# A change to a kernel

A Trainium2 kernel in raw Bass for eight cores. Each change is traced through the code before it is run; then its result is given, and at the end why.

## The inputs

The reference program's inputs, by name, type and shape, before any split over the cores:

~~~text
x: float32 [8, 512, 512]
condB_theta: float32 [8]
condB_phi: float32 [8]
itok_B_34_63: int32 [8]
fside_Bx16xSxS_0: float32 [8, 16, 512, 512]
itok_B_0_15: int32 [8]
condB_dt: float32 [8]
mask_Bx1xSxS_bk0: bool [8, 1, 512, 512]
L1_cond_W_ada: float32 [512, 1024]
L1_cond_b_ada: float32 [1024]
L1_cond_Wq: float32 [512, 512]
L1_cond_bq: float32 [512]
L1_cond_Wk: float32 [512, 512]
L1_cond_bk: float32 [512]
L1_cond_Wv: float32 [512, 512]
L1_cond_bv: float32 [512]
L1_cond_Wo: float32 [512, 512]
L1_cond_bo: float32 [512]
L1_cond_W1: float32 [512, 2048]
L1_cond_b1: float32 [2048]
L1_cond_W2: float32 [2048, 512]
L1_cond_b2: float32 [512]
L1_cond_g2: float32 [512]
L1_cond_beta2: float32 [512]
L2_cond_down_W: float32 [128, 512]
L2_cond_down_b: float32 [128]
L2_cond_up_W: float32 [512, 128]
L2_cond_up_b: float32 [512]
L2_cond_expert_W: float32 [16, 128, 128]
L2_cond_expert_b: float32 [16, 128]
L2_cond_domain_emb: float32 [16, 128]
L2_cond_ln_gamma: float32 [512]
L2_cond_ln_beta: float32 [512]
L3_cond_A_grid: float32 [2, 512, 512]
L3_cond_B_grid: float32 [3, 512, 512]
~~~

## The kernel

This version passes the check below. Parts that the changes do not touch are left out, as marked.

~~~python
import math
from contextlib import ExitStack
import concourse.bass as bass
import concourse.mybir as mybir
from concourse.alu_op_type import AluOpType as ALU
ACT = mybir.ActivationFunctionType
F32 = mybir.dt.float32
F32R = mybir.dt.float32r
BF16 = mybir.dt.bfloat16
I32 = mybir.dt.int32
U8 = mybir.dt.uint8
P = 128
S = 512
D = 512
T = S // P
DT = D // P
HEADS = 16
DH = D // HEADS
GH = P // DH
GROUPS = HEADS // GH
STEPS = GROUPS * T
UNITS = STEPS * GH
# ... lines 23 to 25 left out
FQ = FT // QUARTERS
# ... lines 27 to 38 left out
COL_BK = COL_BQ + GROUPS
COL_DOWN_B = COL_BK + GROUPS
# ... lines 41 to 47 left out
ROW_BV, ROW_BO, ROW_G2, ROW_BETA2 = range(4)
# ... lines 49 to 54 left out
EDGE_ROWS = 2 * LAST
ORDER = (0, LAST, 1, 2)
ENDS = (1, 2, LAST, 0)
JOB_X, JOB_Q0, JOB_K0 = 0, T, T + 1
JOB_V = T + 4
JOB_QK = JOB_V + T
OUTPUT_GROUPS = [range(GROUPS // 2), range(GROUPS // 2, GROUPS - 1), range(GROUPS - 1, GROUPS)]
EARLY_STAGES = len(OUTPUT_GROUPS) - 1
# ... lines 63 to 74 stand in the diff
    if g == 1:
        return range(which - 1, which)
    first = g * T * GH - 23 + 7 * which
    return range(first, first + 4)
def slot_taken(g, which):
    return slot_project(g, which)[-1] + 1
def slot_oa(stage, j):
    if stage == 0:
        return slot_taken(GROUPS - 1, 1) + 1 + (len(OUTPUT_GROUPS[0]) + 1) * j + j // 3
    return (OUTPUT_GROUPS[stage][-1] + 1) * T * GH + 2 + GH * j
# ... lines 85 to 91 stand in the diff
    return JOB_QK + 2 * (g - 2) if g >= 2 else JOB_Q0 + 2 * g
def job_k(g):
    return job_q(g) + 1
def by_rows(array):
# ... lines 96 to 102 left out
def three(hi_lo_left, hi_lo_right):
    return [(hi_lo_left[i], hi_lo_right[j]) for i, j in HI_LO]
class Shared:
    def __init__(self, nc, ctx):
        def sb(name, shape, dt=F32):
            return ctx.enter_context(nc.sbuf_tensor(name, shape, dt))
        def sem(name):
            return ctx.enter_context(nc.semaphore(name))
# ... lines 111 to 125 left out
        self.banks = [ctx.enter_context(nc.psum_tensor(f"shared{i}", [P, 512], F32)) for i in range(SCORE_BANKS)]
    def slot(self, n, part, tiles=DT):
        size = DT * D
        return self.weights[:, n, part * size:(part + 1) * size].rearrange("p (t n) -> p t n", t=tiles)
# ... lines 130 to 132 left out
def attention(nc, a, shared, h):
    with ExitStack() as ctx:
        def sb(name, shape, dt=F32, at=ctx):
            return at.enter_context(nc.sbuf_tensor("at_" + name, shape, dt))
        def sem(name):
            return ctx.enter_context(nc.semaphore("at_" + name))
        def bank(name):
            return ctx.enter_context(nc.psum_tensor("at_" + name, [P, 512], F32))
        ident, x1, raw = shared.ident, shared.x1, shared.raw
# ... lines 142 to 164 stand in the diff
        minus_mean, offset = sb("minus_mean", [P, T]), sb("offset", [P, T])
# ... lines 166 to 180 stand in the diff
        neg_max, sums, spoilt, recip = ([sb(f"{n}{i}", [P, GH]) for i in range(2)]
                                        for n in ("neg_max", "sums", "spoilt", "recip"))
# ... lines 183 to 192 stand in the diff
        norm_rows_in = sem("norm_rows_in")
        ada_in = [sem(f"ada_in{i}") for i in range(DT)]
        raw_in = [sem(f"raw_in{i}") for i in range(3)]
        x_in, mask_landed = [sem(f"x_in{i}") for i in range(2)], sem("mask_landed")
        bias_landed = [sem(f"bias_landed{i}") for i in range(SLOTS)]
# ... lines 198 to 200 left out
        stats_made, rstd_chain, rstd_made, x_ready = sem("stats_made"), sem("rstd_chain"), sem("rstd_made"), sem("x_ready")
        residual_made, residual_chain, residual_scaled = sem("residual_made"), sem("residual_chain"), sem("residual_scaled")
        means_negated, offset_made = sem("means_negated"), sem("offset_made")
        unshifted_made, values_rounded = sem("unshifted_made"), sem("values_rounded")
# ... lines 205 to 225 stand in the diff
        def load_bias(engine, s):
            g, t, slot = s // T, s % T, s % SLOTS
            engine.dma_start(probs[:, slot * GH:(slot + 1) * GH, :],
                             bias_tiles[g * GH:(g + 1) * GH, t].rearrange("h p k -> p h k")).then_inc(bias_landed[slot], 16)
        def bias_seen(engine, s):
            engine.wait_ge(bias_landed[s % SLOTS], 16 * (s // SLOTS + 1))
        def job_bank(n):
# ... lines 233 to 263 stand in the diff
                sp.dma_start(shared.columns[:, :], a["columns"]).then_inc(trig_in, 16)
                sp.dma_start(ada_row[:, :], a["L1_cond_b_ada"].rearrange("(o n) -> o n", o=1)).then_inc(row_in, 16)
                for i in range(2):
                    sp.dma_start(x1[:, i * HX:(i + 1) * HX, :], by_rows(a["x"])[:, i * HX:(i + 1) * HX, :]).then_inc(x_in[i], 16)
# ... lines 268 to 272 left out
                sp.dma_start(raw_q, by_tiles("L1_cond_Wq")).then_inc(raw_in[0], 16)
                sp.dma_start(mask_in[:, :, :], by_rows(a["mask"])).then_inc(mask_landed, 16)
                sp.dma_start(raw_v, by_tiles("L1_cond_Wv")).then_inc(raw_in[2], 16)
                def load_w1(q):
# ... lines 277 to 303 stand in the diff
            def _(pool):
                g_ = nc.gpsimd
                identity(nc, pool, shared.padded, ident, zeroed).then_inc(shared.ident_made, 1)
                g_.memset(shared.power[:, :], -0.5).then_inc(shared.ident_made, 1)
                g_.memset(shared.eps[:, :], EPS).then_inc(shared.ident_made, 1)
                def inverse_deviation(n):
                    t = n % T
                    pool.wait_ge(stats_made, 2 * n + 2)
                    g_.tensor_tensor(rstd[:, t:t + 1], moments[:, t, 1:2], shared.eps[:, :], ALU.add).then_inc(rstd_chain, 1)
                    pool.wait_ge(rstd_chain, n + 1)
                    g_.tensor_tensor(rstd[:, t:t + 1], rstd[:, t:t + 1], shared.power[:, :], ALU.pow).then_inc(rstd_made, 1)
                def masked(u):
# ... lines 316 to 318 left out
                    g_.tensor_tensor(tile, tile, masked_add[:, s % T, :], ALU.add).then_inc(bias_masked, 1)
# ... lines 320 to 330 left out
                for t in range(T):
                    pool.wait_ge(residual_scaled, t + 1)
                    g_.tensor_tensor(x1[:, t, :], x1[:, t, :], bo, ALU.add).then_inc(residual_made, 1)
                pool.wait_ge(mask_made, 1)
                for u in ON_POOL:
# ... lines 336 to 342 left out
            def _(dve):
# ... lines 344 to 359 left out
                for c in range(2):
                    then(v.tensor_scalar(turns[:, c, :], angle[:, c, :], 1 / (2 * math.pi), 0.25 * c, ALU.mult, ALU.add))
                then(v.tensor_scalar(turns[:, :, :], turns[:, :, :], ROUND, None, ALU.add))
                then(v.tensor_scalar(turns[:, :, :], turns[:, :, :], ROUND, None, ALU.subtract))
                for part in (TWO_PI_A, TWO_PI_B, TWO_PI_C):
                    then(v.scalar_tensor_tensor(angle[:, :, :], turns[:, :, :], -part, angle[:, :, :], ALU.mult, ALU.add))
                then(v.tensor_scalar(angle[:, 1, :], angle[:, 1, :], math.pi / 2, None, ALU.add))
                v.tensor_scalar(angle[:, :, :], angle[:, :, :], PI_IN, -PI_IN, ALU.min, ALU.max).then_inc(waved, 1)
                then(v.tensor_scalar(bq[:, :], bq_raw, DH ** -0.5, None, ALU.mult))
                dve.wait_ge(row_in, 16)
                v.tensor_scalar(ada_row[:, 0:D], ada_row[:, 0:D], 1.0, None, ALU.add).then_inc(ones_made, 1)
                dve.wait_ge(shared.ident_made, 3)
                v.tensor_copy(ident_bf[:, :], ident[:, :]).then_inc(consts, 1)
                def rotate(i):
                    half = slice(i * HX, (i + 1) * HX)
                    for c in range(2):
# ... lines 376 to 378 left out
                        v.scalar_tensor_tensor(first, first, cos, rot[:, 0, c, half, :], ALU.mult, ALU.add).then_inc(rotated, 1)
# ... lines 380 to 392 left out
                def take_columns():
                    for c, row in enumerate((scale_row, shift_row)):
                        dve.wait_ge(cond_made, c + 1)
                        v.tensor_tensor(diagonal[:, c, :, :], row[:, :].rearrange("p (n t) -> p t n", t=DT),
                                        ident[:, :].rearrange("p (o n) -> p o n", o=1).to_broadcast([P, DT, P]), ALU.mult).then_inc(cond_chain, 1)
                    for c in range(2):
                        dve.wait_ge(cond_chain, c + 1)
                        v.tensor_reduce(cond_cols[:, c * DT:(c + 1) * DT], diagonal[:, c, :, :],
                                        mybir.AxisListType.X, ALU.add).then_inc(cond_taken, 1)
                    dve.wait_ge(cond_taken, 2)
                def in_order(row):
                    return row.rearrange("p (f c) -> p f c", c=4)
                def scale_residual(t):
                    if t == 0:
                        dve.wait_ge(job_taken, JOB_X + DT)
# ... lines 408 to 410 left out
                    v.tensor_tensor(x1[:, t, :], unshifted[:, t, :], shift_row[:, :], ALU.add).then_inc(residual_scaled, 1)
                def take_rest(job, nth, lo, hi, bias=None):
                    dve.wait_ge(rounded, nth)
                    source = in_shape(job_bank(job), lo)
                    if bias is None:
                        v.tensor_tensor(lo, source, hi.bitcast(F32), ALU.subtract).then_inc(hid_taken if job in JOB_H else job_taken, 1)
                    else:
                        v.scalar_tensor_tensor(lo, source, bias, hi.bitcast(F32), ALU.add, ALU.subtract).then_inc(job_taken, 1)
                def rest_q(g):
                    take_rest(job_q(g), T + 2 * g + 1, q_parts(g)[1], q_parts(g)[0], bq[:, g:g + 1])
                def rest_k(g):
                    take_rest(job_k(g), T + 2 * g + 2, k_parts(g)[1], k_parts(g)[0], bk[:, g:g + 1])
                def columns_of(part, j):
                    return part[:, :, j * P:(j + 1) * P]
                take_columns()
                for t in range(DT):
# ... lines 427 to 430 left out
                    v.tensor_scalar(xt[1][:, t, :], unshifted[:, t, :], cond_cols[:, DT + t:DT + t + 1], None, ALU.add).then_inc(job_taken, 1)
                dve.wait_ge(weights_rounded, QUERIES_ROUNDED)
                v.scalar_tensor_tensor(wq[1], raw_q, DH ** -0.5, wq[0].bitcast(F32), ALU.mult, ALU.subtract).then_inc(queries_split, 1)
# ... lines 434 to 437 left out
                def take_v(t):
                    if t == 0:
                        dve.wait_ge(rows_in, 16)
                    dve.wait_ge(job_filled, JOB_V + t + 1)
# ... lines 442 to 454 stand in the diff
                    dve.wait_ge(probs_turned, u + 1)
                    if s >= 2:
                        dve.wait_ge(ctx_ready, s - 1)
                    v.tensor_copy(probs_t[s % 2][:, head, :, :].rearrange("p t k -> p (t k)"),
                                  ps_p[u % 2][:, :]).then_inc(turned_taken[u % 2], 1)
                def spoil(s):
                    dve.wait_ge(scores_biased, GH * (s + 1))
                    v.tensor_scalar(spoilt[s % 2][:, :], neg_max[s % 2][:, :], 1.0e10, 0.0, ALU.mult, ALU.mult).then_inc(recip_made, 1)
                def invert(s):
                    dve.wait_ge(probs_ready, GH * (s + 1))
# ... lines 465 to 467 left out
                def join_spoilt(s):
                    dve.wait_ge(recip_made, 2 * s + 2)
                    v.tensor_tensor(recip[s % 2][:, :], recip[s % 2][:, :], spoilt[s % 2][:, :], ALU.add).then_inc(recip_ready, 1)
                def take_ctx(s):
                    g, t = s // T, s % T
                    dve.wait_ge(recip_copied, s + 1)
                    v.tensor_tensor(ctx_t[:, g, t * P:(t + 1) * P], ps_ctx[s % 2], recip_b[s % 2][:, :],
                                    ALU.mult).then_inc(ctx_taken, 1)
                def round_w1(q, t):
                    if t == 0:
                        last = (JOB_V + T - 1, job_q(GROUPS - 1), job_k(GROUPS - 1), job_k(GROUPS - 1))[q]
# ... lines 479 to 481 left out
                def new_x1_a(stage, j):
# ... lines 483 to 485 left out
                    else:
                        dve.wait_ge(job_taken, n - T + 1)
                    dve.wait_ge(job_filled, n + 1)
                    v.tensor_tensor(x1[:, j, :], job_bank(n)[:, :], x1[:, j, :], ALU.add).then_inc(job_taken, 1)
                def new_x1(j):
                    dve.wait_ge(job_taken, JOB_OA + T * (EARLY_STAGES - 1) + j + 1)
                    dve.wait_ge(job_filled, JOB_O[j] + 1)
                    v.tensor_tensor(x1[:, j, :], job_bank(JOB_O[j])[:, :], x1[:, j, :], ALU.add).then_inc(job_taken, 1)
                    dve.wait_ge(job_taken, JOB_O[j] + 1)
# ... lines 495 to 497 left out
                def scale_normal(j):
                    dve.wait_ge(stats_made, 2 * (T + j) + 2)
                    if j == 0:
                        dve.wait_ge(norm_rows_in, 16)
                        dve.wait_ge(probs_turned, UNITS)
                    v.scalar_tensor_tensor(normed[j], x1[:, j, :], moments[:, j, 0:1], g2,
                                           ALU.subtract, ALU.mult).then_inc(hid_scaled, 1)
                def rest_h(j):
                    take_rest(JOB_H[j], T + 2 * GROUPS + j + 1, columns_of(h[1], j), columns_of(h[0], j))
                last_steps = UNITS + TAKE + 2
                for t in range(last_steps):
                    if t < UNITS:
# ... lines 510 to 513 left out
                    if 0 <= t - TAKE < UNITS and (t - TAKE) % GH in DVE_HEADS:
                        take_turned(t - TAKE)
                    step = t // GH - 1
                    if t % GH == 0 and 1 <= step <= STEPS:
                        join_spoilt(step - 1)
                    if t % GH == 0 and 0 <= step < STEPS:
                        spoil(step)
                    if t % GH == GH - 1 and 0 <= step < STEPS:
                        invert(step)
                    for g in range(1, GROUPS):
# ... lines 524 to 529 left out
                    if t >= TAKE_CTX and (t - TAKE_CTX) % GH == 0 and (t - TAKE_CTX) // GH < STEPS:
                        take_ctx((t - TAKE_CTX) // GH)
                    for q, at in enumerate(W1_AT):
                        if 0 <= t - at - 1 < DT and q not in W1_ON_POOL:
                            rest_w1(dve, nc.vector, q, [t - at - 1])
                        if 0 <= t - at < DT:
                            round_w1(q, t - at)
# ... lines 537 to 540 left out
                    for j in range(T - 1):
                        if t == slot_o(j) + 1 and t < UNITS + 2:
# ... lines 543 to 545 left out
                take_ctx(STEPS - 1)
# ... lines 547 to 554 left out
            def _(act):
                def round_job(job, out, bias=0.0):
                    if job in JOB_H:
                        act.wait_ge(hid_filled, JOB_H.index(job) + 1)
                    else:
                        act.wait_ge(job_filled, job + 1)
                    source = in_shape(job_bank(job), out)
# ... lines 562 to 572 stand in the diff
                    act.wait_ge(scores_biased, u + 1)
                    tile = probs[:, u % RING, :]
                    nc.scalar.activation(tile, tile, ACT.Exp, scale=-1.0, bias=neg_max[s % 2][:, head:head + 1],
                                         accum_out=sums[s % 2][:, head:head + 1]).then_inc(probs_ready, 1)
                def take_turned(u):
                    s, head = u // GH, u % GH
                    act.wait_ge(probs_turned, u + 1)
                    if s >= 2:
                        act.wait_ge(ctx_ready, s - 1)
                    nc.scalar.copy(probs_t[s % 2][:, head, :, :].rearrange("p t k -> p (t k)"),
                                   ps_p[u % 2][:, :]).then_inc(turned_taken[u % 2], 1)
                def copy_recip(s):
                    act.wait_ge(recip_spread, s + 1)
                    if s >= 2:
                        act.wait_ge(ctx_taken, s - 1)
                    nc.scalar.copy(recip_b[s % 2][:, :], ps_recip[s % 2]).then_inc(recip_copied, 1)
# ... lines 589 to 592 left out
                def turn_x(i):
                    half = slice(i * HX, (i + 1) * HX)
# ... lines 595 to 618 left out
                round_weights(raw_in[0], raw_q, wq, DH ** -0.5)
                act.wait_ge(mask_landed, 16)
                nc.scalar.activation(masked_add[:, :, :], mask_in[:, :, :], ACT.Identity, scale=MASKED).then_inc(mask_made, 1)
# ... lines 622 to 625 left out
                for t in range(UNITS + TAKE):
                    for g in range(1, GROUPS):
                        if t == slot_taken(g, 0):
                            round_q(g)
                        if t == slot_taken(g, 1):
                            round_k(g)
                    if 0 <= t - TAKE < UNITS and (t - TAKE) % GH not in DVE_HEADS:
# ... lines 633 to 640 stand in the diff
                    if t >= CONTEXT and (t - CONTEXT) % GH == 0:
                        copy_recip((t - CONTEXT) // GH)
                for s in range((UNITS + TAKE - CONTEXT - 1) // GH + 1, STEPS - 1):
                    copy_recip(s)
                def make_divisor(j):
                    act.wait_ge(rstd_made, T + j + 1)
                    if j == 0:
                        act.wait_ge(probs_turned, UNITS)
                    nc.scalar.activation(divisors[j], ident[:, :], ACT.Identity, scale=rstd[:, j:j + 1]).then_inc(divisor_made, 1)
                make_divisor(0)
                copy_recip(STEPS - 1)
                for j in range(1, T):
                    make_divisor(j)
                    round_job(JOB_H[j - 1], h[0][:, :, (j - 1) * P:j * P])
                nc.scalar.activation(unused[:, :], shared.power[:, :], ACT.Gelu_apprx_sigmoid)
                round_job(JOB_H[LAST], h[0][:, :, LAST * P:])
            @block.tensor
            def _(pe):
                def bank_free(n):
                    before = [k for k in range(n) if job_bank(k) is job_bank(n)]
                    if before:
# ... lines 662 to 669 stand in the diff
                        bank_free(n)
                    for k in range(first, last):
                        lhs, rhs = products[k]
                        product = nc.tensor.matmul(job_bank(n)[:, :], lhs, rhs, start=(k == 0), stop=(k == len(products) - 1))
                    if last == len(products):
                        product.then_inc(job_filled, 1)
                def project(which, g, first=0, last=None):
                    w, cols = (wq, wk)[which], slice(g * P, (g + 1) * P)
                    job((job_q, job_k)[which](g), [(w[i][:, t, cols], xt[j][:, t, :]) for i, j in HI_LO for t in range(DT)],
                        first, last)
                def values(t):
                    cols = slice(t * P, (t + 1) * P)
                    job(JOB_V + t, [(xt[i][:, k, cols], wv[j][:, k, :]) for i, j in HI_LO for k in range(DT)])
                def turn_tile(n, source):
                    bank_free(n)
# ... lines 685 to 716 stand in the diff
                        pe.wait_ge(residual_scaled, T)
                    if u >= 2:
                        pe.wait_ge(turned_taken[u % 2], u // 2)
                    for t in range(T):
                        last = nc.tensor.transpose(ps_p[u % 2][:, t * P:(t + 1) * P],
                                                   probs[:, u % RING, t * P:(t + 1) * P], ident[:, :])
                    last.then_inc(probs_turned, 1)
                def context(s):
                    g = s // T
                    if s < 2:
# ... lines 727 to 734 stand in the diff
                            last = nc.tensor.matmul(ps_ctx[s % 2][head * DH:(head + 1) * DH, :], v_sb[:, t, col:col + DH],
                                                    probs_t[s % 2][:, head, t, :], start=(t == 0), stop=(t == T - 1))
                    last.then_inc(ctx_ready, 1)
                def spread(s):
                    pe.wait_ge(recip_ready, s + 1)
                    for head in range(GH):
                        last = nc.tensor.matmul(ps_recip[s % 2][head * DH:(head + 1) * DH, :],
                                                recip[s % 2][:, head:head + 1].to_broadcast([P, DH]), ident[:, :],
                                                start=True, stop=True)
                    last.then_inc(recip_spread, 1)
                def turn_normed(j):
                    n = JOB_H[j]
                    if j == 0:
                        pe.wait_ge(norm_rows_in, 16)
                    bank_free(n)
                    for last, source, matrix in ((False, beta2, ident[:, :]), (True, normed[j], divisors[j])):
# ... lines 751 to 753 left out
                        for t in range(DT):
                            product = nc.tensor.matmul(job_bank(n)[:, t * P:(t + 1) * P], source[:, t * P:(t + 1) * P], matrix,
                                                       start=not last and t == 0, stop=last and t == DT - 1)
                    product.then_inc(hid_filled, 1)
                def output_a(stage, j, k):
                    groups = OUTPUT_GROUPS[stage]
                    if k == 0:
                        pe.wait_ge(wo_in, 16)
                        pe.wait_ge(ctx_taken, groups[-1] * T + j + 1)
                    job(JOB_OA + T * stage + j, [(ctx_t[:, g, j * P:(j + 1) * P], wo[:, g, :]) for g in groups], k, k + 1)
                def output(j):
                    pe.wait_ge(ctx_taken, STEPS - T + j + 1)
                    job(JOB_O[j], [(ctx_t[:, GROUPS - 1, j * P:(j + 1) * P], wo[:, GROUPS - 1, :])])
                def keep_warm(count):
                    for _ in range(count):
                        nc.tensor.matmul(ps_ctx[0], ident[:, :], ident[:, :], start=True, stop=True)
                pe.wait_ge(shared.ident_made, 3)
                keep_warm(WARM_UP[0])
                def cond_rows(lhs, rhs, start=False, stop=False):
                    for c, out in enumerate((scale_row, shift_row)):
                        product = nc.tensor.matmul(out[:, :], lhs, rhs[:, c * D:(c + 1) * D], start=start, stop=stop)
                        if stop:
                            product.then_inc(cond_made, 1)
# ... lines 777 to 791 left out
                for which, landed in ((1, KEYS_ROUNDED), (0, QUERIES_ROUNDED)):
                    pe.wait_ge(weights_rounded, landed)
                    for t in range(DT):
                        pe.wait_ge(rounded, t + 1)
                        project(which, 0, t, t + 1)
                    for t in range(DT):
                        pe.wait_ge(job_taken, JOB_X + t + 1)
                        project(which, 0, DT + t, DT + t + 1)
                for which in range(2):
# ... lines 801 to 808 stand in the diff
                        if t == slot_v(0):
                            pe.wait_ge(values_split, 1)
                        values(t - slot_v(0))
                    if 0 <= t - CONTEXT < UNITS and (t - CONTEXT) % GH == 0:
                        context((t - CONTEXT) // GH)
                        spread((t - CONTEXT) // GH)
# ... lines 815 to 818 left out
                    for g in range(1, GROUPS):
                        for which in range(2):
                            slots = slot_project(g, which)
                            if t in slots:
                                share = len(HI_LO) * DT // len(slots)
                                project(which, g, (t - slots[0]) * share, (t - slots[0] + 1) * share)
# ... lines 825 to 831 left out
                pe.wait_ge(scores_biased, UNITS)
# ... lines 833 to 837 left out
FED = SCORE_BANKS
FIRST_TOKENS, LAST_TOKENS = slice(0, S // 2), slice(S // 2, S)
def feed(nc, shared, h, i, tokens):
    n, part = i // FQ, slice(i % FQ * P, (i % FQ + 1) * P)
    pairs = [pair for t in range(DT) for pair in
             three([shared.slot(n, k)[:, t, part] for k in range(2)], [h[k][:, t, tokens] for k in range(2)])]
    for k, (lhs, rhs) in enumerate(pairs):
        last = nc.tensor.matmul(shared.banks[i % SCORE_BANKS][:, tokens], lhs, rhs, start=(k == 0 and tokens.start == 0),
                                stop=(k == len(pairs) - 1 and tokens.stop == S))
    return last
def feed_forward(nc, a, shared, h, out_dram):
    with ExitStack() as ctx:
        def sb(name, shape, dt=F32, at=ctx):
            return at.enter_context(nc.sbuf_tensor("ff_" + name, shape, dt))
        def sem(name):
            return ctx.enter_context(nc.semaphore("ff_" + name))
        def bank(name):
            return ctx.enter_context(nc.psum_tensor("ff_" + name, [P, 512], F32))
        ident, x1, raw, columns = shared.ident, shared.x1, shared.raw, shared.columns
        stats, moments, rstd = shared.stats, shared.moments, shared.rstd
        w2 = [[shared.slot(q, part, FQ) for part in range(2)] for q in range(QUARTERS)]
        by_row = sb("by_row", [P, T, 2, D])
        with ExitStack() as early:
            act32 = sb("act32", [P, 2, S], at=early)
            raw2 = sb("raw2", [P, FQ, D], at=early)
            b2 = sb("b2", [P, D], at=early)
        with ExitStack() as late:
            cols, neighbours = sb("cols", [P, 2, W], at=late), sb("neighbours", [P, D], at=late)
            x2t, mix_grid, q = sb("x2t", [P, DT, P], at=late), sb("mix_grid", [P, D], at=late), sb("q", [P, W], at=late)
        sb("under_acts", [P, 2 * S + FQ * D + D])
        by_col = sb("by_col", [P, T, 2, D])
        centre = raw
        acts = [sb(f"act_{part}", [P, FT, S], F32R) for part in ("hi", "lo")]
        rows = sb("rows", [P, 3, D])
        up_b, gamma, beta = (rows[:, n, :] for n in (ROW_UP_B, ROW_GAMMA, ROW_BETA))
# ... lines 873 to 880 left out
        LOWER = 32
# ... lines 882 to 886 left out
        ps_f = shared.banks
        acc = [bank(f"acc{i}") for i in range(2)]
        ps_t, ps_d, ps_u = bank("ps_t"), bank("ps_d"), bank("ps_u")
# ... lines 890 to 916 left out
        with nc.Block() as block:
            @block.sync
            def _(sp):
# ... lines 920 to 922 left out
                sp.dma_start(b2[:, :], a["L1_cond_b2"].partition_broadcast(P)).then_inc(b2_in, 16)
                sp.dma_start(down_t[:, :, :], a["down_t"].rearrange("(t p) n -> p t n", p=P)).then_inc(adapter_in, 16)
                sp.dma_start(up_t[:, :], a["up_t"]).then_inc(adapter_in, 16)
                sp.dma_start(rows[:, :, :], a["adapter_rows"].partition_broadcast(P)).then_inc(rows_in, 16)
                sp.dma_start(edges[:, :, :].rearrange("p a b -> p (a b)"), a["edge_weights"].partition_broadcast(P)).then_inc(consts, 16)
# ... lines 928 to 944 left out
                def load_edge(n, edge, row):
                    first = edge * LOWER + 2 * n
                    sp.dma_start(edge_rows[first:first + 2, :], by_row[row:row + 1, ORDER[n], :, :]).then_inc(edge_in, 16)
# ... lines 948 to 952 left out
                for n, t in enumerate(ENDS):
# ... lines 954 to 957 left out
            def _(pool):
                g_ = nc.gpsimd
                pool.wait_ge(rows_in, 16)
                for n, t in enumerate(ORDER):
                    pool.wait_ge(turned, n + 1)
                    g_.tensor_tensor(x1[:, t, :], x1[:, t, :], up_b, ALU.add).then_inc(x2_biased, 1)
                    if n == LAST:
                        pool.wait_ge(rows_made, 2 * LAST)
                        g_.tensor_tensor(neighbours[:, :], dn(t - 1), up(t + 1), ALU.add).then_inc(neighbours_made, 1)
                    pool.wait_ge(stats_made, 2 * n + 2)
                    g_.tensor_tensor(rstd[:, t:t + 1], moments[:, t, 1:2], shared.eps[:, :], ALU.add).then_inc(rstd_chain, 1)
# ... lines 969 to 980 left out
                g_.tensor_tensor(centre[:, t, :], centre[:, t, :], neighbours[:, :], ALU.add).then_inc(centre_made, 1)
            @block.vector
            def _(dve):
# ... lines 984 to 989 left out
                def prepare_experts():
# ... lines 991 to 996 left out
                    then(v.tensor_scalar(unpicked[:, :], valid[:, :], -1.0, 1.0, ALU.mult, ALU.add))
                    then(v.tensor_tensor(shifts[:, 0, :], columns[:, COL_EXPERT_B:COL_EXPERT_B + EXPERTS], pick_b[:, :], ALU.mult))
                    then(v.tensor_tensor(shifts[:, 1, :], columns[:, COL_DOMAIN_E:COL_DOMAIN_E + EXPERTS], pick_e[:, :], ALU.mult))
                    then(v.tensor_reduce(shift[:, :], shifts[:, :, :], mybir.AxisListType.XY, ALU.add))
# ... lines 1001 to 1003 left out
                def add_expert(e):
                    then(v.scalar_tensor_tensor(expert[(e + 1) % 2][:, :], experts[:, e, :], pick_b[:, e:e + 1],
                                                expert[e % 2][:, :], ALU.mult, ALU.add))
                def rest_w2(n, half, split):
                    dve.wait_ge(w2_rounded, n + 1)
                    tiles = slice(half * FQ // 2, (half + 1) * FQ // 2)
# ... lines 1010 to 1019 left out
                for i in range(FT):
# ... lines 1021 to 1024 left out
                    if i == 2:
                        dve.wait_ge(b2_in, 16)
                        v.tensor_tensor(x1[:, :, :], x1[:, :, :], b2[:, :].unsqueeze(1).to_broadcast([P, T, D]), ALU.add).then_inc(x1_biased, 1)
                    if i % FQ in (1, 2) and i > FQ:
                        rest_w2(i // FQ - 1, i % FQ - 1, w2_split)
                    if i in EXPERTS_AT:
                        first = EXPERTS_AT.index(i) * FQ
                        for e in range(first, first + FQ):
                            add_expert(e)
                    if i == EXPERTS_AT[-1]:
                        v.sem_inc(expert_made, 1)
                        for n, diagonal in enumerate(diagonals):
# ... lines 1037 to 1045 left out
                def add(out, first, second):
                    return v.tensor_tensor(out, first, second, ALU.add)
                def grids_sum():
                    dve.wait_ge(w2_split, 2 * (QUARTERS - 1))
                    dve.wait_ge(grid_chain, 3)
                    v.scalar_tensor_tensor(centre[:, :, :], by_row[:, :, 1, :], 2.0, by_col[:, :, 0, :], ALU.mult, ALU.add).then_inc(grids_made, 1)
                    dve.wait_ge(grids_made, 1)
                    add(centre[:, :, :], centre[:, :, :], by_col[:, :, 1, :]).then_inc(grids_made, 1)
                def new_x2(n):
# ... lines 1055 to 1058 left out
                    add(x1[:, t, :], acc[n % 2][:, :], x1[:, t, :]).then_inc(x2_made, 1)
                def field(n):
# ... lines 1061 to 1064 left out
                    add(f, ps_u[:, :], f).then_inc(y_made, 1)
# ... lines 1066 to 1071 left out
                def end_field(n):
# ... lines 1073 to 1076 left out
                    v.scalar_tensor_tensor(ps_u[:, :], f, rstd[:, t:t + 1], beta, ALU.mult, ALU.add).then_inc(f_made, 1)
                def row_fields(n):
# ... lines 1079 to 1092 left out
                    v.scalar_tensor_tensor(q[:, 0:W:D + 1], q[:, 0:W:D + 1], 3.0, q[:, 3:D - 1:D - 5], ALU.mult, ALU.add).then_inc(row_chain, 1)
# ... lines 1094 to 1098 left out
                    v.scalar_tensor_tensor(dn(t), slope[:, :], -1.0, dn(t), ALU.mult, ALU.add).then_inc(rows_made, 1)
                    add(up(t), slope[:, :], up(t)).then_inc(rows_made, 1)
                def edge_columns(n):
                    dve.wait_ge(cols_made, 2 * n + 2)
                    for c, (out, first) in enumerate(((0, 1), (D + 1, D + 1 - T))):
                        v.tensor_tensor(col_p[:, c, :, :], cols[:, :, first:first + T],
                                        edges[:, c, :].rearrange("p (a k) -> p a k", a=2), ALU.mult).then_inc(edge_chain, 1)
                    for c, out in enumerate((0, D + 1)):
                        dve.wait_ge(edge_chain, 4 * n + c + 1)
                        v.tensor_reduce(cols[:, 1 - c, out:out + 1], col_p[:, c, :, :], mybir.AxisListType.XY, ALU.add).then_inc(edge_chain, 1)
                def add_columns(n, u, signal):
# ... lines 1110 to 1116 left out
                    v.scalar_tensor_tensor(c, neighbours_of, half_dt[:, 0:1], c, ALU.mult, ALU.add).then_inc(signal, 1)
# ... lines 1118 to 1123 left out
                for n, t in enumerate(ORDER):
# ... lines 1125 to 1135 left out
            def _(act):
# ... lines 1137 to 1151 left out
                for n, t in enumerate(ORDER):
# ... lines 1153 to 1164 left out
                for n, diagonal in enumerate(slope_diagonals):
# ... lines 1166 to 1179 left out
            def _(pe):
                for i in range(FT):
# ... lines 1182 to 1185 left out
                    last = feed(nc, shared, h, i, LAST_TOKENS if i < FED else slice(0, S))
# ... lines 1187 to 1212 left out
                for n, t in enumerate(ORDER):
# ... lines 1214 to 1255 left out
                for edge, out in enumerate((first_out, last_out)):
                    part = slice(edge * LOWER, edge * LOWER + EDGE_ROWS)
# ... lines 1258 to 1271 left out
def constants():
# ... lines 1273 to 1277 left out
    for n, t in enumerate(ORDER):
        for edge, pair in enumerate(weights(t)):
            row = (0, P - 1)[edge]
# ... lines 1281 to 1295 left out
        shared = Shared(nc, ctx)
        with ExitStack() as scope:
            h = [scope.enter_context(nc.sbuf_tensor(f"h_{part}", [P, DT, S], F32R)) for part in ("hi", "lo")]
        attention(nc, a, shared, h)
        feed_forward(nc, a, shared, h, out_dram)
def kernel(**inputs):
# ... lines 1302 to 1319 left out
    def columns_of(c):
        ints = np.array([given["itok_B_34_63"][c], given["itok_B_0_15"][c]], np.int32).view(np.float32)
        scalars = np.array([given["condB_theta"][c], given["condB_phi"][c], given["condB_dt"][c]], np.float32)
        rows = np.broadcast_to(np.concatenate([scalars, ints]), (P, 5))
# ... lines 1324 to 1343 left out
~~~

## The check

Each version is built for the chip and then run in the instruction-level simulator with its race detector on. The run must end, and the outputs must be finite and agree with the reference within bounds. A version can fail by a data race, a semaphore race, a deadlock, NaN or inf, wrong values, a read of memory that it has not written, or a refusal by the build. The simulator fills memory that was never written with NaN and refuses most reads of bytes that still belong to an earlier tile.

## Change 1, to the kernel above

~~~diff
--- before.py
+++ after.py
@@ -63,12 +63,11 @@
 JOB_OA = JOB_QK + 2 * (GROUPS - 2)
 JOB_O = range(JOB_OA + EARLY_STAGES * T, JOB_OA + (EARLY_STAGES + 1) * T)
 JOB_H = range(JOB_O[-1] + 1, JOB_O[-1] + 1 + T)
-SLOTS = 5
+SLOTS = 8
 RING = SLOTS * GH
 SCORE_BANKS = 3
-TURN, TAKE, CONTEXT, TAKE_CTX = 3, 3, 9, 11
+TURN, TAKE, CONTEXT, TAKE_CTX = 4, 4, 9, 11
 DVE_HEADS = (1,)
-UNSTACKED = 2 * GH
 def slot_v(t):
     return 1 + t
 def slot_project(g, which):
@@ -85,7 +84,7 @@
 def slot_o(j):
     return UNITS + (0, GH, GH + 2, GH + 3)[j]
 W1_ON_POOL = (0, QUARTERS - 1)
-W1_AT, W1_LOADED = (14, 30, 43, 53), (8, 11, 14)
+W1_AT, W1_LOADED = (14, 30, 43, 53), (3, 6, 9)
 W1_FIRST_REST = 23
 ON_POOL = range(3, UNITS, 2)
 def job_q(g):
@@ -142,23 +141,20 @@
         stats, moments, rstd = shared.stats, shared.moments, shared.rstd
         wv, wq, wk, xt = ([shared.slot(n, part) for part in range(2)] for n in (SLOT_V, SLOT_QW, SLOT_KW, SLOT_X))
         bq_raw, bk = (shared.columns[:, c:c + GROUPS] for c in (COL_BQ, COL_BK))
-        KR = 3 * DH
         with ExitStack() as early:
             w_ada = sb("w_ada", [P, DT, 2 * D], at=early)
             mask_in = sb("mask_in", [P, T, S], U8, at=early)
             ada_row = sb("ada_row", [1, 2 * D], at=early)
             ones = sb("ones", [1, P], at=early)
-            sb("beside_stacks", [P, 3 * DT * S - DT * 2 * D - T * S // 4 - 2 * D - P], at=early)
+            sb("beside_v", [P, 4 * S - T * S // 4 - 2 * D - P], at=early)
             rot = sb("rot", [P, 2, 2, T, P], at=early)
             unshifted = rot[:, :, :, :, :].rearrange("p a b t n -> p (a b t n)").rearrange("p (t n) -> p t n", t=DT)
             diagonal = unshifted[:, 0:2, :].rearrange("p c (t n) -> p c t n", t=DT)
-        with ExitStack() as late:
-            sb("under_h", [P, 2 * DT * S], at=late)
-        stacks = [[sb(f"{n}_stack{i}", [KR, GH, S], F32R) for n in "qk"] for i in range(2)]
-        q_stack, k_stack = [s[0] for s in stacks], [s[1] for s in stacks]
+        parts_of = [[[sb(f"{n}_{part}{i}", [P, S], F32R)[:, :] for part in ("hi", "lo")] for n in "qk"] for i in range(2)]
+        v_sb = sb("v_sb", [P, T, D])
+        wo = sb("wo", [P, DT, D])
         rows = sb("rows", [P, 4, D])
         bv, bo, g2, beta2 = (rows[:, n, :] for n in (ROW_BV, ROW_BO, ROW_G2, ROW_BETA2))
-        wo = sb("wo", [P, DT, D])
         masked_add, ident_bf = sb("masked_add", [P, T, S], BF16), sb("ident_bf", [P, P], BF16)
         bq = sb("bq", [P, GROUPS])
         cond_cols = sb("cond_cols", [P, 2 * DT])
@@ -166,15 +162,11 @@
         angle, turns, waves = (sb(n, [P, 2, 4]) for n in ("angle", "turns", "waves"))
         unused = sb("unused", [P, 1])
         step_x, silu = sb("step_x", [P, 2]), sb("silu", [P, DT])
-        v_sb = sb("v_sb", [P, T, D])
-        later_q, later_k = ([sb(f"{n}_{part}", [P, S], F32R)[:, :] for part in ("hi", "lo")] for n in "qk")
-        with ExitStack() as early:
-            first_q, first_k = ([sb(f"first_{n}_{part}", [P, S], F32R, at=early)[:, :] for part in ("hi", "lo")] for n in "qk")
         ctx_t = sb("ctx_t", [P, GROUPS, S])
         def q_parts(g):
-            return later_q if g else first_q
+            return parts_of[g % 2][0]
         def k_parts(g):
-            return later_k if g else first_k
+            return parts_of[g % 2][1]
         probs = sb("probs", [P, RING, S])
         normed, divisors = [probs[:, j, :] for j in range(T)], [probs[:, T + j, 0:P] for j in range(T)]
         probs_t = [sb(f"probs_t{i}", [P, GH, T, P]) for i in range(2)]
@@ -183,10 +175,10 @@
         recip_b = [sb(f"recip_b{i}", [P, P]) for i in range(2)]
         raw_v, raw_k = (p[:, :, :, :].rearrange("p a b c -> p a (b c)") for p in probs_t)
         raw_q = ctx_t[:, :, :]
-        ps_s = shared.banks
+        ps_s = shared.banks + [bank("ps_s3")]
         ps_p = [bank(f"ps_p{i}") for i in range(2)]
-        ps_x = [bank(f"ps_x{i}") for i in range(2)]
-        ps_ctx, ps_recip = ([bank[:, n * P:(n + 1) * P] for bank in ps_x] for n in range(2))
+        ps_x = bank("ps_x")
+        ps_ctx, ps_recip = ([ps_x[:, n * P:(n + 1) * P] for n in pair] for pair in ((0, 1), (2, 3)))
         ps_m = bank("ps_m")
         scale_row, shift_row = ps_p
         trig_in, row_in, rows_in, wo_in = sem("trig_in"), sem("row_in"), sem("rows_in"), sem("wo_in")
@@ -205,21 +197,15 @@
         mask_made, bias_masked = sem("mask_made"), sem("bias_masked")
         rounded, weights_rounded = sem("rounded"), sem("weights_rounded")
         queries_split, keys_split, values_split = sem("queries_split"), sem("keys_split"), sem("values_split")
-        stacked = [[sem(f"{n}_stacked{i}") for n in "qk"] for i in range(2)]
         job_filled, job_taken = sem("job_filled"), sem("job_taken")
-        scores_ready, scores_biased, probs_ready = sem("scores_ready"), sem("scores_biased"), sem("probs_ready")
+        scores_ready = [sem(f"scores_ready{i}") for i in range(GH)]
+        scores_biased, probs_ready = sem("scores_biased"), sem("probs_ready")
         probs_turned = sem("probs_turned")
         turned_taken = [sem(f"turned_taken{i}") for i in range(2)]
         recip_made, recip_ready, recip_spread, recip_copied = sem("recip_made"), sem("recip_ready"), sem("recip_spread"), sem("recip_copied")
         ctx_ready, ctx_taken = sem("ctx_ready"), sem("ctx_taken")
         hid_scaled, divisor_made, hid_taken = sem("hid_scaled"), sem("divisor_made"), sem("hid_taken")
         hid_filled = sem("hid_filled")
-        STACKS = 16 * 3 * GH
-        FIRST, SECOND = range(GH // 2), range(GH // 2, GH)
-        STACK_AT = {}
-        for n in range(2, GROUPS):
-            for after, which, heads in zip((3, 4, 5, 6), (0, 0, 1, 1), (FIRST, SECOND) * 2):
-                STACK_AT.setdefault((n - 1) * T + after, []).append((n, which, heads))
         bias_tiles = a["fside_Bx16xSxS_0"].rearrange("h (p t) k -> h t p k", t=T)
         x4 = x1[:, :, :].rearrange("p t (c f) -> p t c f", c=4)
         HX = T // 2
@@ -233,31 +219,17 @@
             if n < JOB_Q0:
                 return (ps_m, ps_s[2], ps_s[1], ps_s[0])[n]
             if n >= JOB_O[0]:
-                return (ps_m, ps_p[0], ps_m, ps_p[1], ps_x[0], ps_p[0], ps_m, ps_x[1])[n - JOB_O[0]]
-            if n in (JOB_K0 + 1, JOB_K0 + 2):
-                return ps_x[JOB_K0 + 2 - n]
-            if n >= JOB_QK or n % 2 == 0:
+                return (ps_m, ps_p[0], ps_m, ps_p[1], ps_s[GH - 1], ps_p[0], ps_m, ps_x)[n - JOB_O[0]]
+            if n >= JOB_QK:
                 return ps_m
-            return ps_x[1] if n > JOB_K0 else ps_x[0]
+            return (ps_m, ps_x, ps_x, ps_m, ps_x, ps_m, ps_x, ps_m)[n - JOB_Q0]
         def in_shape(bank, out):
             return bank[:, :] if len(out.shape) == 2 else bank[:, :].rearrange("p (t n) -> p t n", t=T)
-        def stacks_landed(engine, g, which):
-            engine.wait_ge(stacked[g % 2][which], STACKS * (g // 2 + 1))
         def rest_w1(engine, ops, q, tiles=range(DT)):
             for t in tiles:
                 engine.wait_ge(shared.w1_rounded, DT * q + t + 1)
                 ops.tensor_tensor(shared.slot(q, 1)[:, t, :], raw[:, t, :], shared.slot(q, 0)[:, t, :].bitcast(F32),
                                   ALU.subtract).then_inc(shared.w1_split, 1)
-        def stack(engine, g, which, heads):
-            parts, out, order = ((q_parts(g), q_stack, (0, 0, 1)), (k_parts(g), k_stack, (0, 1, 0)))[which]
-            job = (job_q, job_k)[which](g)
-            engine.wait_ge(job_taken, job + 1)
-            if g >= 2:
-                engine.wait_ge(scores_ready, (g - 1) * T * GH)
-            for head in heads:
-                for row, part in enumerate(order):
-                    engine.dma_start(out[g % 2][row * DH:(row + 1) * DH, head, :].bitcast(F32),
-                                     parts[part][head * DH:(head + 1) * DH, :].bitcast(F32)).then_inc(stacked[g % 2][which], 16)
         with nc.Block() as block:
             @block.sync
             def _(sp):
@@ -277,27 +249,22 @@
                     if q:
                         sp.wait_ge(shared.w1_split, DT * q)
                     sp.dma_start(raw[:, :, :], a["L1_cond_W1"][:, q * D:(q + 1) * D].rearrange("(t p) n -> p t n", p=P)).then_inc(shared.w1_in, 16)
-                for s in range(STEPS):
-                    if s < SLOTS:
-                        load_bias(sp, s)
-                    else:
-                        sp.wait_ge(probs_turned, GH * (s - SLOTS) + GH)
+                for s in range(SLOTS):
+                    load_bias(sp, s)
                     if s == 0:
                         sp.dma_start(rows[:, ROW_BV:ROW_BO + 1, :], a["attention_rows"][ROW_BV:ROW_BO + 1].partition_broadcast(P)).then_inc(rows_in, 16)
-                    for group, which, heads in STACK_AT.get(s, []):
-                        stack(sp, group, which, heads)
-                    if s in W1_LOADED:
-                        load_w1(W1_LOADED.index(s) + 1)
-                    if s == SLOTS - 1:
-                        stack(sp, 0, 0, range(GH))
+                    if s == 2:
                         load_w1(0)
-                        stack(sp, 1, 0, range(GH))
+                    if s == 4:
+                        sp.wait_ge(residual_scaled, T)
                         sp.dma_start(wo[:, :, :], by_tiles("L1_cond_Wo")).then_inc(wo_in, 16)
-                        sp.wait_ge(residual_scaled, T)
-                        stack(sp, 1, 1, range(GH))
+                    if s == 5:
                         sp.dma_start(shared.ids[:, :], a["expert_ids"].partition_broadcast(P)).then_inc(shared.expert_in, 16)
                         sp.dma_start(shared.experts[:, :, :], a["experts_t"]).then_inc(shared.expert_in, 16)
-                        sp.dma_start(rows[:, ROW_G2:ROW_BETA2 + 1, :], a["attention_rows"][ROW_G2:ROW_BETA2 + 1].partition_broadcast(P)).then_inc(norm_rows_in, 16)
+                sp.dma_start(rows[:, ROW_G2:ROW_BETA2 + 1, :], a["attention_rows"][ROW_G2:ROW_BETA2 + 1].partition_broadcast(P)).then_inc(norm_rows_in, 16)
+                for q, s in enumerate(W1_LOADED, 1):
+                    sp.wait_ge(probs_turned, GH * (s + 1))
+                    load_w1(q)
                 sp.wait_ge(shared.w1_split, DT * QUARTERS)
                 sp.dma_start(raw[:, :, :], a["L1_cond_W2"][0:D].rearrange("(t p) n -> p t n", p=P)).then_inc(shared.w2_in[0], 16)
             @block.gpsimd
@@ -442,13 +409,13 @@
                     v.tensor_tensor(v_sb[:, t, :], job_bank(JOB_V + t)[:, :], bv, ALU.add).then_inc(job_taken, 1)
                 def bias_and_max(u):
                     s, head = u // GH, u % GH
-                    dve.wait_ge(scores_ready, u + 1)
+                    dve.wait_ge(scores_ready[head], s + 1)
                     if u in ON_POOL:
                         dve.wait_ge(bias_masked, ON_POOL.index(u) + 1)
                     else:
                         bias_seen(dve, s)
                     tile = probs[:, u % RING, :]
-                    v.tensor_tensor_reduce(tile, ps_s[u % SCORE_BANKS][:, :], tile, -1.0, 3.0e38, ALU.add, ALU.min,
+                    v.tensor_tensor_reduce(tile, ps_s[head][:, :], tile, -1.0, 3.0e38, ALU.add, ALU.min,
                                            neg_max[s % 2][:, head:head + 1]).then_inc(scores_biased, 1)
                 def take_turned(u):
                     s, head = u // GH, u % GH
@@ -562,11 +529,11 @@
                     nc.scalar.activation(out, source, ACT.Identity, bias=bias).then_inc(rounded, 1)
                 def round_q(g):
                     if g >= 2:
-                        stacks_landed(act, g - 1, 0)
+                        act.wait_ge(scores_ready[GH - 1], T * (g - 1))
                     round_job(job_q(g), q_parts(g)[0], bq[:, g:g + 1])
                 def round_k(g):
                     if g >= 2:
-                        stacks_landed(act, g - 1, 1)
+                        act.wait_ge(scores_ready[GH - 1], T * (g - 1))
                     round_job(job_k(g), k_parts(g)[0], bk[:, g:g + 1])
                 def exponent(u):
                     s, head = u // GH, u % GH
@@ -633,8 +600,6 @@
                         take_turned(t - TAKE)
                     if t < UNITS:
                         exponent(t)
-                    if t < GH:
-                        stack(act, 0, 1, [t])
                     if t >= TAKE and (t - TAKE) % GH == GH - 1 and (t - TAKE) // GH + SLOTS < STEPS:
                         act.wait_ge(probs_turned, t - TAKE + 1)
                         load_bias(act, (t - TAKE) // GH + SLOTS)
@@ -662,8 +627,10 @@
                         pe.wait_ge(job_taken, before[-1] + 1)
                     if n in (JOB_O[1], JOB_O[3]):
                         pe.wait_ge(turned_taken[0 if n == JOB_O[1] else 1], UNITS // 2)
-                    if n in (JOB_H[0], JOB_H[3]):
-                        pe.wait_ge(ctx_taken, STEPS if n == JOB_H[3] else STEPS - 1)
+                    if n == JOB_H[0]:
+                        pe.wait_ge(scores_biased, UNITS)
+                    if n == JOB_H[3]:
+                        pe.wait_ge(ctx_taken, STEPS)
                 def job(n, products, first=0, last=None):
                     last = len(products) if last is None else last
                     if first == 0:
@@ -685,32 +652,26 @@
                     for t in range(DT):
                         last = nc.tensor.transpose(job_bank(n)[:, t * P:(t + 1) * P], source[:, t * P:(t + 1) * P], ident[:, :])
                     last.then_inc(job_filled, 1)
-                def scores(u):
-                    s, head = u // GH, u % GH
+                def scores(s):
                     g, t = s // T, s % T
-                    if u == 0:
+                    if s == 0:
                         pe.wait_ge(mask_made, 1)
                         pe.wait_ge(consts, 1)
-                        pe.wait_ge(job_taken, JOB_K0 + 1)
-                    if u == UNSTACKED or g and u % (T * GH) == 0:
-                        for which in range(2):
-                            stacks_landed(pe, g, which)
-                    if u >= SCORE_BANKS:
-                        pe.wait_ge(scores_biased, u - SCORE_BANKS + 1)
-                    if u < UNSTACKED:
-                        rows_of = slice(head * DH, (head + 1) * DH)
-                        products = three([part[rows_of, t * P:(t + 1) * P] for part in q_parts(0)],
-                                         [part[rows_of, :] for part in k_parts(0)])
-                    else:
-                        products = [(q_stack[g % 2][:KR, head, t * P:(t + 1) * P], k_stack[g % 2][:KR, head, :])]
-                    for k, (lhs, rhs) in enumerate(products):
-                        product = nc.tensor.matmul(ps_s[u % SCORE_BANKS][:, :], lhs, rhs, start=(k == 0),
-                                                   stop=u in ON_POOL and k == len(products) - 1)
-                    if u in ON_POOL:
-                        product.then_inc(scores_ready, 1)
-                        return
-                    nc.tensor.matmul(ps_s[u % SCORE_BANKS][:, :], ident_bf[:, :], masked_add[:, t, :],
-                                     start=False, stop=True).then_inc(scores_ready, 1)
+                    if t == 0:
+                        pe.wait_ge(job_taken, job_k(g) + 1)
+                    if s:
+                        pe.wait_ge(scores_biased, GH * s)
+                    for k, (i, j) in enumerate(((0, 0), (0, 1), (1, 0))):
+                        for head in range(GH):
+                            rows_of, alone = slice(head * DH, (head + 1) * DH), GH * s + head in ON_POOL
+                            product = nc.tensor.matmul(ps_s[head][:, :], q_parts(g)[i][rows_of, t * P:(t + 1) * P], k_parts(g)[j][rows_of, :],
+                                                       start=(k == 0), stop=alone and k == 2)
+                            if alone and k == 2:
+                                product.then_inc(scores_ready[head], 1)
+                    for head in range(GH):
+                        if GH * s + head not in ON_POOL:
+                            nc.tensor.matmul(ps_s[head][:, :], ident_bf[:, :], masked_add[:, t, :],
+                                             start=False, stop=True).then_inc(scores_ready[head], 1)
                 def turn(u):
                     pe.wait_ge(probs_ready, u + 1)
                     if u < 2:
@@ -727,8 +688,8 @@
                         pe.wait_ge(job_taken, JOB_V + T)
                     for i in range(2):
                         pe.wait_ge(turned_taken[i], 2 * s + 2)
-                    if s >= 2:
-                        pe.wait_ge(ctx_taken, s - 1)
+                    if s:
+                        pe.wait_ge(ctx_taken, s)
                     for t in range(T):
                         for head in range(GH):
                             col = g * P + head * DH
@@ -801,8 +762,8 @@
                     pe.wait_ge((queries_split, keys_split)[which], 1)
                     project(which, 0, 2 * DT)
                 for t in range(-1, slot_o(LAST) + 1):
-                    if 0 <= t < UNITS:
-                        scores(t)
+                    if 0 <= t < UNITS and t % GH == 0:
+                        scores(t // GH)
                     if 0 <= t - TURN < UNITS:
                         turn(t - TURN)
                     if 0 <= t - slot_v(0) < T:
~~~

### Trace

1. The diff, hunk by hunk.
 - Constants: SLOTS 5→8 (RING 32), TURN and TAKE 3→4, UNSTACKED removed, W1_LOADED (3, 6, 9).
 - SBUF: stacks, first_q/k and later_q/k removed; `parts_of` (8 × [P,S]) added; `v_sb` and `wo` moved to the bottom; filler renamed, same size.
 - PSUM: a fourth score bank `ps_s3`; one `ps_x` holds both `ps_ctx` and both `ps_recip`.
 - Semaphores: `stacked` removed; `scores_ready` becomes four; `bias_landed` grows to eight.
 - `job_bank` remapped; `stack` and `stacks_landed` removed.
 - SP: eight bias loads without waits; W1, wo and others reordered.
 - DVE: `ps_s[head]` and `scores_ready[head]`. ACT: `round_q/k` wait on `scores_ready[3]`; its stack call goes.
 - PE: `bank_free` waits, `scores(s)` for a whole step, `context` waits `ctx_taken` s.

2. Does it fit? In KiB per partition, the bottom was 32 of stacks, then rows 8, wo 8, masked_add 4, v_sb 8, later parts 8, ctx_t 8 (over first parts), probs 40: 116. Now it is parts 16, v_sb 8, wo 8, rows 8, masked_add 4, ctx_t 8, probs 64: 116. The unchanged small tensors remain, so the total does not grow by a byte. PSUM: 3 shared + 1 + 2 + 1 + 1 = 8 banks, exactly the eight of the PSUM page. Semaphores change by +3 +3 −4 = +2.

3. What lies under the moved tensors? Early: w_ada at 0–16 KiB; mask_in 2, ada_row 4, ones 0.5 and filler 384×4 = 1.5 end at 24; rot is 24–32. So parts_of covers w_ada, v_sb covers mask_in/ada_row/ones, and wo covers rot.
 - parts_of: `round_job` waits `job_filled`, which PE raises after the conditioning matmuls that read w_ada.
 - v_sb: could mask_in still be read by ACT? `take_v` waits for `JOB_V + t + 1`; V0 is issued at t=1, after `scores(0)` at t=0 waited `mask_made, 1`. Ordered.
 - wo: rot is also `unshifted`, read by `scale_residual`. SP now has `sp.wait_ge(residual_scaled, T)` directly before the wo DMA. The xt[1] reads of unshifted precede it on DVE, whose X increments `scale_residual` awaits.
 - h, 16 KiB, is written by late `round_job(JOB_H...)` after all score reads of parts_of.

4. Reuse of parts_of. Group 2 overwrites group 0's q and k. `round_q(2)` runs at ACT t=13 and waits `scores_ready[GH - 1], T * (g - 1)` = 4. Head 3 has u=3, 7, 11, 15, all in `range(3,UNITS,2)`, so its increment sits on the k=2, head=3 matmul, the last reader of q/k in the step. The Trainium skill's TensorE page says matmuls start and finish in program order, so all four heads are finished. DVE's low part follows through `rounded`. Group 3 waits 8, after step 7 at PE t=28; ACT takes it at t=29. No cycle, and no reader left behind.

5. `scores(s)`. Step 0 waits `job_taken, job_k(0)+1` = 6, covering the X jobs in ps_s[0..2] and Q0, K0. Four heads use four row groups and four banks, so different row tiles never share a bank. Each bank receives start at k=0, then k=1, k=2, then stop either there or on the mask product. Step 0: heads 0, 1, 2 are masked on PE, head 3 alone. Step 1: heads 0, 2 masked, 1 and 3 alone. Each `scores_ready[head]` therefore rises once per step, matching `s + 1`. The next step waits `scores_biased, GH * s`, so all four DVE reads are done. The full-row mask product following the row-tile products in one bank is a mode change the skill does not forbid; its collision warning concerns row tiles of one tiling mode.

6. Can that coarse wait lock? PE t=4s needs DVE's `bias_and_max(4s-1)`. DVE iterations before it use turns of units up to 4s−6, issued by PE at t≤4s−2. `take_ctx(s-3)` in iteration 4s−1 follows the bias, and its spread is at PE 4s−3. At s=15, PE t=60 needs unit 59, in DVE iteration 59. All producers precede. neg_max[s%2] is rewritten at 4s after `invert(s-2)`, DVE t=4s−1, which waited its probs_ready.

7. The single ps_x bank. Could DVE read ctx or ACT read recip while PE writes the other half? PE does context(s), spread(s). ACT copies after `recip_spread`; DVE `take_ctx(s)` waits `recip_copied, s + 1`; context(s+1) waits `ctx_taken, s+1`. The bank is strictly serial. spread's start clears bits over ctx, but PSUM rules keep data and the ctx group is closed. Timing: context(s) is PE t=9+4s, take_ctx(s−1) is DVE t=7+4s, its spread PE t=5+4s, its join DVE t=4s+4. For s=15: context at 69, take_ctx(14) at 67. The final take_ctx(15) is after the loop of 70 trips, and join_spoilt(15) at 68 is inside it.

8. Job banks. Jobs 4–11: m,x,x,m,x,m,x,m. Q1 at t=−1 waits K0 taken (6); K1 at t=0 waits Q0; V0 at t=1 waits 7; V1 waits 8; V2 waits 9; V3 at t=4 waits 10. DVE iterations 0–3 need only scores(0), already issued; whether the hidden rest_q(1) and take_v slots fall that early cannot be read, though nothing moves them. Context(0) waits `JOB_V + T`. JOB_H[0] in ps_s3 waits `scores_biased, UNITS`; JOB_H[3] in ps_x waits `ctx_taken, STEPS`. `keep_warm` writes ps_ctx[0]; calls after the printed first one, if any, are in hidden lines.

9. Turn pipeline. turn(u) at t=u+4 needs turned_taken of u−2 from t=u+2. turn(63) is at t=67, before JOB_O[1] at 68 and JOB_O[3] at 71, which use ps_p. take_turned writes probs_t over raw_v/raw_k: V0 at t=1 waited values_split, turn(0) is t=4, so ordered.

10. Bias ring. SP loads steps 0–7; ACT at t=4k+7 waits `probs_turned` 4k+4 and loads k+8 into slot k, ending with 15 at t=35. Step 8 starts at t=32 with its load at t=7. Each slot semaphore sees 16, then 32, the second issued only after the first was consumed. PE turn(3) at t=7 serves the first wait without ACT progress past it.

11. W1. load_w1(1..3) wait probs_turned 16, 28, 40 (PE t=19, 31, 43) and splits 4, 8, 12; rounding starts at DVE t=30, 43, 53. Split 8 ends near t=34, split 12 near 47, so no rounding waits for a load that waits for it. Pool's q=0 split needs no later SP load. load_w1(0) has lost the `job_taken` wait that came with the stack call; earlier users of `raw` would matter, but none is printed and the allocation is hidden.

12. Weighing: neither space, counts, reuse nor waits produce a failure. Riskiest is the shared ps_x bank, closed by `pe.wait_ge(ctx_taken, s)` with `recip_copied`. Remaining doubt is hidden use of raw and hidden job-taking slots. The forecast is a pass.

Verdict before the run: it passes the check (chance of passing: 82 in 100).

### Result

The version passed the check.

## Why change 1 passed

A near version failed with a data race:

~~~text
RaceCondition: Single-core race (core 0)
WRITE(at_rot) without proper synchronization with prior op WRITE(at_rows) that updates at_rows_in to 16, but this WRITE only waited on at_rows_in >= 0. The prior op is SDMA packets on HWDGE queue of SP (qSPDynamicHW) engines 0,1,2,3,4,5,6,7,8,9,10,11,12,13,14,15 (#13 on engine 0).
Prior Instruction I-65 :  SP DMACopy out=[dt.float32@at_rows_set:[[2048, 128], [1, 1024]]] in=[dt.float32@in_attention_rows_set:[[0, 128], [1, 1024]]] queue=qSPDynamicHW mode=Copy oob_is_err=True cce_op=AluOpType.bypass single_packet=False ant_dge_precooked=True  update:S[at_rows_in]+=16
[cut]
~~~

From that version to this one:

~~~diff
--- before.py
+++ after.py
@@ -147,13 +147,11 @@
             ada_row = sb("ada_row", [1, 2 * D], at=early)
             ones = sb("ones", [1, P], at=early)
-            sb("beside_parts", [P, 4 * S - T * S // 4 - 2 * D - P], at=early)
+            sb("beside_v", [P, 4 * S - T * S // 4 - 2 * D - P], at=early)
             rot = sb("rot", [P, 2, 2, T, P], at=early)
             unshifted = rot[:, :, :, :, :].rearrange("p a b t n -> p (a b t n)").rearrange("p (t n) -> p t n", t=DT)
             diagonal = unshifted[:, 0:2, :].rearrange("p c (t n) -> p c t n", t=DT)
-        with ExitStack() as late:
-            sb("under_h", [P, 2 * DT * S], at=late)
-        parts_of = [None, [[sb(f"odd_{n}_{part}", [P, S], F32R)[:, :] for part in ("hi", "lo")] for n in "qk"]]
+        parts_of = [[[sb(f"{n}_{part}{i}", [P, S], F32R)[:, :] for part in ("hi", "lo")] for n in "qk"] for i in range(2)]
+        v_sb = sb("v_sb", [P, T, D])
         wo = sb("wo", [P, DT, D])
-        parts_of[0] = [[sb(f"even_{n}_{part}", [P, S], F32R)[:, :] for part in ("hi", "lo")] for n in "qk"]
         rows = sb("rows", [P, 4, D])
         bv, bo, g2, beta2 = (rows[:, n, :] for n in (ROW_BV, ROW_BO, ROW_G2, ROW_BETA2))
@@ -165,5 +163,4 @@
         unused = sb("unused", [P, 1])
         step_x, silu = sb("step_x", [P, 2]), sb("silu", [P, DT])
-        v_sb = sb("v_sb", [P, T, D])
         ctx_t = sb("ctx_t", [P, GROUPS, S])
         def q_parts(g):
~~~

The easiest place to break is the early SBUF region. `w_ada` takes 16 KiB per partition; `mask_in`, `ada_row`, `ones` and `beside_v` bring it to 24, so `rot` is 24 to 32 KiB. After the early stack closes, the change lays `parts_of` (16 KiB), `v_sb` (8) and `wo` (8) over exactly those 32. `rows` therefore starts at 32, clear of `rot`.

That matters because SP loads `rows` at `s == 0` with no wait for `rot`'s users, while the later `wo` load follows `sp.wait_ge(residual_scaled, T)`.

The near version put `v_sb` high and `wo` between the odd and even parts. If `under_h` holds no space, the order is odd 0 to 8, `wo` 8 to 16, even 16 to 24, `rows` 24 to 32: exactly `rot`. The message names that pair, WRITE(at_rot) against the DMA into `at_rows`; the writing instruction is cut, likely a write in `turn_x` or through one of the views `unshifted` and `diagonal`. The printed `at=late` frees `under_h` and puts `rows` at 24, so the overlap follows from the printed code as well as from the message.

The rule comes from the message: a write over bytes that a DMA has written needs proper synchronization with that DMA, such as a wait on its semaphore. The simulator pass proves nothing about the chip; not run there.

The trace in hindsight. The forecast was right. Steps 3 to 7 decided it: SBUF reuse, score counts and the serialised `ps_x`. One detail is wrong: step 1 says the eight bias loads on SP have no waits, but loads 5 to 7 stand behind `sp.wait_ge(residual_scaled, T)` in the same loop.

Step 2 counts `under_h` as nothing without saying so; if it stayed allocated, the old sum would be 132 KiB, not 116. The total does not grow either way, and the near message fits 116.

Step 3 orders `wo` against `rot` but never checks that `rows`, loaded without that wait, lies above `rot`; step 12 ranks `ps_x` riskier. Steps 8 and 11 left open hidden job slots and earlier users of `raw`; the pass settles these for the simulated run only.

To carry over. When tensors are reordered over a freed early region, add up the offsets and check each tensor that lands on old bytes: its first load must wait for the old users, or it must lie clear of them.
